# A change to a kernel

A Trainium2 kernel in Tile. Each change is traced through the code before it is run; then its result is given, and at the end why.

## The inputs

From the reference program:

~~~python
kernel_name = 'mk_seq_preln_d1_jaxref_r2_9c740d'
~~~

The reference program's inputs, by name, type and shape:

~~~text
L0_attn_x: float32 [8, 1024, 512]
L0_attn_W_DQ: float32 [512, 128]
L0_attn_W_UQ: float32 [128, 512]
L0_attn_W_QR: float32 [128, 256]
L0_attn_W_DKV: float32 [512, 128]
L0_attn_W_UK: float32 [128, 512]
L0_attn_W_UV: float32 [128, 512]
L0_attn_W_KR: float32 [512, 16]
L0_attn_W_O: float32 [512, 512]
L0_ffn_w_gate: float32 [1408, 512]
L0_ffn_w_up: float32 [1408, 512]
L0_ffn_w_down: float32 [512, 1408]
~~~

## The kernel

This version passes the check below.

~~~python
from collections import deque
from contextlib import ExitStack
import numpy as np
import concourse.bass as bass
import concourse.tile as tile
from concourse import mybir
from concourse.masks import make_identity
from concourse._compat import with_exitstack
F32 = mybir.dt.float32
U32 = mybir.dt.uint32
AF = mybir.ActivationFunctionType
ALU = mybir.AluOpType
AX = mybir.AxisListType
PSUM = bass.MemoryType.PSUM
P = 128
B, S, D = 8, 1024, 512
NH, DH, DR = 16, 32, 16
LAT = 128
FF = 1408
EPS = 1e-5
NQ = NH // 4
U = 512
NT = U // P
NDC = D // P
NFC = FF // P
BLK = 16
FCH = [(0, 512), (512, 512), (1024, 384)]
SM_SCALE = 1.0 / float(np.sqrt(np.float32(DH + DR)))
E_HI = float(np.exp(80.0 * SM_SCALE))
E_LO = float(np.exp(-80.0 * SM_SCALE))
EXP_MASK = 0x7F800000
MAGIC = 1.5 * 2.0**22
BELOW_ONE = 1.0 - 2.0**-24
@with_exitstack
def tile_mla_then_fp4_ffn(
    ctx: ExitStack,
    tc: tile.TileContext,
    x: bass.AP,
    w_dq: bass.AP,
    w_q: bass.AP,
    w_dkv: bass.AP,
    w_uk: bass.AP,
    w_uv: bass.AP,
    w_kr: bass.AP,
    w_o: bass.AP,
    w_gate: bass.AP,
    w_up: bass.AP,
    w_down: bass.AP,
    rope: bass.AP,
    fold: bass.AP,
    out: bass.AP,
):
    nc = tc.nc
    const = ctx.enter_context(tc.tile_pool(name="const", bufs=1))
    p1 = ctx.enter_context(tc.tile_pool(name="p1", bufs=1))
    p2 = ctx.enter_context(tc.tile_pool(name="p2", bufs=2))
    p3 = ctx.enter_context(tc.tile_pool(name="p3", bufs=3))
    p4 = ctx.enter_context(tc.tile_pool(name="p4", bufs=4))
    small = ctx.enter_context(tc.tile_pool(name="small", bufs=2))
    ps_sc = ctx.enter_context(tc.tile_pool(name="ps_sc", bufs=2, space=PSUM))
    ps_av = ctx.enter_context(tc.tile_pool(name="ps_av", bufs=1, space=PSUM))
    ps_t = ctx.enter_context(tc.tile_pool(name="ps_t", bufs=2, space=PSUM))
    ident = const.tile([P, P], F32, name="ident")
    make_identity(nc, ident)
    ones = const.tile([P, DH], F32, name="ones")
    nc.vector.memset(ones, 1.0)
    neg_half = const.tile([P, 1], F32, name="neg_half")
    nc.vector.memset(neg_half, -0.5)
    wdq = const.tile([P, NDC, LAT], F32, name="wdq")
    wdkv = const.tile([P, NDC, LAT], F32, name="wdkv")
    wkr = const.tile([P, NDC, 32], F32, name="wkr")
    wqc = const.tile([P, NH, DH], F32, name="wqc")
    wqr = const.tile([P, NH, DH], F32, name="wqr")
    wuk = const.tile([P, NH, DH], F32, name="wuk")
    wuv = const.tile([P, NH * DH], F32, name="wuv")
    wo = const.tile([P, NDC, D], F32, name="wo")
    rope_sb = const.tile([P, S], F32, name="rope_sb")
    fold_sb = const.tile([P, 4, 32], F32, name="fold_sb")
    wg_T = const.tile([P, NDC, FF], F32, name="wg_T")
    wu_T = const.tile([P, NDC, FF], F32, name="wu_T")
    wd_T = const.tile([P, NFC, D], F32, name="wd_T")
    def rows_of(u, t):
        b, hf = divmod(u, 2)
        r0 = hf * U + t * P
        return b, slice(r0, r0 + P)
    def load_x(u, t, pool, tag):
        b, rows = rows_of(u, t)
        xt = pool.tile([P, D], F32, tag=tag, name=f"{tag}_{u}_{t}")
        nc.sync.dma_start(out=xt, in_=x[b, rows, :])
        return xt
    ahead = {t: load_x(0, t, p2, "xl") for t in range(2)}
    nc.scalar.dma_start(out=wdkv, in_=w_dkv.rearrange("(c p) n -> p c n", p=P))
    nc.scalar.dma_start(out=wdq, in_=w_dq.rearrange("(c p) n -> p c n", p=P))
    nc.scalar.dma_start(out=wkr, in_=w_kr.rearrange("(c p) n -> p c n", p=P)[:, :, 32:64])
    for g in range(4):
        nc.scalar.dma_start(out=rope_sb[32 * g : 32 * g + 32, :], in_=rope[32:64, :])
        for k in range(4):
            nc.scalar.dma_start(out=fold_sb[32 * g : 32 * g + 32, k, :], in_=fold[32:64, 32:64])
    by_head = lambda w: w.rearrange("p (h n) -> p h n", n=64)
    nc.scalar.dma_start(out=wqc, in_=by_head(w_q)[:, :, 0:32])
    nc.scalar.dma_start(out=wqr, in_=by_head(w_q)[:, :, 32:64])
    nc.scalar.dma_start(out=wuk, in_=by_head(w_uk)[:, :, 0:32])
    nc.scalar.dma_start(out=wuv, in_=w_uv)
    nc.scalar.dma_start(out=wo, in_=w_o.rearrange("(c p) n -> p c n", p=P))
    def bank(name):
        return ps_t.tile([P, 512], F32, tag="t", name=name)
    def turn(src, dst, n):
        pt = bank("pt").rearrange("p (n k) -> p n k", k=P)
        for i in range(n):
            nc.tensor.transpose(pt[:, i, :], src[:, i * P : (i + 1) * P], ident)
        nc.scalar.copy(dst, pt[:, 0:n, :])
    def quantize(q, width):
        nb = width // BLK
        q3 = q.rearrange("p (b k) -> p b k", k=BLK)
        am = p1.tile([P, 88], F32, tag="am", name="am")[:, :nb]
        sc = p1.tile([P, 88], F32, tag="sc", name="sc")[:, :nb]
        rs = p1.tile([P, 88], F32, tag="rs", name="rs")[:, :nb]
        nc.vector.tensor_reduce(am, q3, AX.X, ALU.max, apply_absolute_value=True)
        nc.vector.tensor_scalar(sc, am, 1.0 / 6.0, None, ALU.mult)
        nc.vector.scalar_tensor_tensor(rs, sc, -4.0, am, ALU.mult, ALU.add)
        nc.vector.scalar_tensor_tensor(rs, sc, -2.0, rs, ALU.mult, ALU.add)
        nc.vector.scalar_tensor_tensor(sc, rs, 1.0 / 6.0, sc, ALU.mult, ALU.add)
        nc.vector.tensor_scalar(sc, sc, 1e-12, None, ALU.max)
        nc.vector.reciprocal(rs, sc)
        nc.vector.tensor_scalar(rs, rs, BELOW_ONE, None, ALU.mult)
        step = width if width <= 512 else width // 2
        for o in range(0, width, step):
            part, bl = q[:, o : o + step], slice(o // BLK, (o + step) // BLK)
            nbl = step // BLK
            part3 = part.rearrange("p (b k) -> p b k", k=BLK)
            m = p1.tile([P, FF // 2], F32, tag="m", name="m")[:, :step]
            nc.vector.tensor_tensor(
                part3, part3, rs[:, bl].unsqueeze(2).to_broadcast([P, nbl, BLK]), ALU.mult
            )
            nc.vector.tensor_scalar(
                m.bitcast(U32), part.bitcast(U32), EXP_MASK, None, ALU.bitwise_and
            )
            nc.vector.tensor_scalar(m, m, 1.0, MAGIC, ALU.max, ALU.mult)
            nc.vector.tensor_tensor(part, part, m, ALU.add)
            nc.vector.tensor_tensor(part, part, m, ALU.subtract)
            nc.vector.tensor_tensor(
                part3, part3, sc[:, bl].unsqueeze(2).to_broadcast([P, nbl, BLK]), ALU.mult
            )
    def weight_pieces():
        chunks = []
        for c in range(NFC):
            rows = slice(c * P, (c + 1) * P)
            chunks.append((w_gate[rows, :], wg_T[:, :, rows], D))
            chunks.append((w_up[rows, :], wu_T[:, :, rows], D))
        for c in range(NDC):
            rows = slice(c * P, (c + 1) * P)
            for off, width in FCH:
                f0 = off // P
                chunks.append(
                    (w_down[rows, off : off + width], wd_T[:, f0 : f0 + width // P, rows], width)
                )
        before = []
        def piece(chunk):
            if chunk is not None:
                src, dst, width = chunk
                raw = p2.tile([P, FF], F32, tag="h", name="wraw")[:, :width]
                nc.sync.dma_start(out=raw, in_=src)
                quantize(raw, width)
            if before:
                turn(*before.pop())
            if chunk is not None:
                before.append((raw, dst, width // P))
        return [(0.5, lambda c=c: piece(c)) for c in [*chunks, None]]
    def normed(src, dst):
        st = small.tile([P, 6], F32, tag="st", name="st")
        mv = small.tile([P, 2], F32, tag="mv", name="mv")
        ve = small.tile([P, 1], F32, tag="ve", name="ve")
        rstd = small.tile([P, 1], F32, tag="rstd", name="rstd")
        nc.vector.bn_stats(st, src)
        nc.vector.bn_aggr(mv, st)
        nc.vector.tensor_scalar(ve, mv[:, 1:2], EPS, None, ALU.add)
        nc.gpsimd.tensor_tensor(rstd, ve, neg_half, ALU.pow)
        nc.vector.tensor_scalar(dst, src, mv[:, 0:1], rstd, ALU.subtract, ALU.mult)
    proj = {}
    def project_pieces(u):
        hf = u % 2
        state = {}
        def norm(t):
            if t in ahead:
                xt = ahead.pop(t)
            else:
                xt = load_x(u, t, p2, "xl")
            normed(xt, xt)
            state[t] = xt
        def rows_turned(t):
            g, k = divmod(t, 2)
            if k == 0:
                state["xnT"] = p1.tile([P, NDC, 256], F32, tag="xnT", name=f"xnT_{u}_{g}")
            turn(state.pop(t), state["xnT"][:, :, k * P : (k + 1) * P], NDC)
        def latent(g):
            if g == 0:
                proj[u] = tuple(
                    pool.tile([P, U], F32, tag=tag, name=f"{tag}_{u}")
                    for pool, tag in ((p2, "cq"), (p2, "ckv"), (p3, "kr"))
                )
            cq, ckv, kr = proj[u]
            xnT = state["xnT"]
            cols = slice(g * 256, (g + 1) * 256)
            pr = bank("pr")
            for i in range(NDC):
                nc.tensor.matmul(
                    pr[32 * i : 32 * i + 32, :256],
                    lhsT=wkr[:, i, :],
                    rhs=xnT[:, i, :],
                    start=True,
                    stop=True,
                )
            krp = p1.tile([P, 256], F32, tag="krp", name="krp")
            tab = rope_sb[:, hf * U + g * 256 : hf * U + (g + 1) * 256]
            nc.vector.tensor_tensor(krp, pr[:, :256], tab, ALU.mult)
            for w, dst in ((wdkv, ckv), (wdq, cq)):
                pp = bank("pp")
                for i in range(NDC):
                    nc.tensor.matmul(
                        pp[:, :256],
                        lhsT=w[:, i, :],
                        rhs=xnT[:, i, :],
                        start=(i == 0),
                        stop=(i == NDC - 1),
                    )
                nc.scalar.copy(dst[:, cols], pp[:, :256])
            pf = bank("pf")
            nc.tensor.matmul(
                pf[:, :256], lhsT=fold_sb.rearrange("p a b -> p (a b)"), rhs=krp, start=True, stop=True
            )
            nc.scalar.copy(kr[:, cols], pf[:, :256])
        def piece(k):
            if k == 0:
                norm(0)
                norm(1)
            elif k in (1, 2):
                rows_turned(k - 1)
            elif k == 3:
                latent(0)
                norm(2)
                norm(3)
            elif k in (4, 5):
                rows_turned(k - 2)
            else:
                latent(1)
        cost = (0.0, 0.5, 0.5, 4.5, 0.5, 0.5, 4.5)
        return [(cost[k], lambda k=k: piece(k)) for k in range(7)]
    values = {}
    def project_v(u):
        _, ckv, _ = proj[u]
        v = p2.tile([P, NT, NH * DH], F32, tag="v", name=f"v_{u}")
        for t in range(NT):
            pv = bank("pv")
            nc.tensor.matmul(
                pv, lhsT=ckv[:, t * P : (t + 1) * P], rhs=wuv, start=True, stop=True
            )
            nc.scalar.copy(v[:, t, :], pv)
        values[u] = v
    keys = {}
    def project_quad(u, hq):
        b, hf = divmod(u, 2)
        cq, ckv, _ = proj[u]
        heads = slice(4 * hq, 4 * hq + 4)
        quad = lambda w: w[:, heads, :].rearrange("p h n -> p (h n)")
        pk = bank("pk")
        nc.tensor.matmul(pk, lhsT=quad(wuk), rhs=ckv, start=True, stop=True)
        if hf == 0:
            kT = p4.tile([P, U], F32, tag="kT0", name=f"kT0_{u}_{hq}")
        else:
            kT = p2.tile([P, U], F32, tag="kT1", name=f"kT1_{u}_{hq}")
        nc.scalar.copy(kT, pk)
        keys[u, hq] = kT
        pq = bank("pq")
        nc.tensor.matmul(pq, lhsT=quad(wqc), rhs=cq, start=True, stop=True)
        qc = p2.tile([P, U], F32, tag="qc", name=f"qc_{u}_{hq}")
        nc.scalar.copy(qc, pq)
        pr = bank("pqr")
        nc.tensor.matmul(pr, lhsT=quad(wqr), rhs=cq, start=True, stop=True)
        qr = p2.tile([P, U], F32, tag="qr", name=f"qr_{u}_{hq}")
        nc.vector.tensor_tensor(qr, pr, rope_sb[:, hf * U : (hf + 1) * U], ALU.mult)
        return qc, qr
    pending = deque()
    def flush(n):
        while len(pending) > n:
            pending.popleft()()
    def score_step(u, hq, j, qc, qr, acc, aT):
        b, hf = divmod(u, 2)
        first_q = max(0, j - 4 * hf)
        off = first_q * P
        uk = 2 * b + j // 4
        blk = slice((j % 4) * P, (j % 4 + 1) * P)
        pairs = [ps_sc.tile([P, 2, 512], F32, tag="sc", name="sc_ps") for _ in range(2)]
        for keys_T, q_T, begin in ((keys[uk, hq], qc, True), (proj[uk][2], qr, False)):
            for i in range(4):
                rows = slice(32 * i, 32 * i + 32)
                nc.tensor.matmul(
                    pairs[i // 2][:, i % 2, off:],
                    lhsT=keys_T[rows, blk],
                    rhs=q_T[rows, off:],
                    start=begin,
                    stop=not begin,
                    tile_position=(32 * i, 0),
                )
        weights = []
        for sc in pairs:
            pT = p4.tile([P, 2, 512], F32, tag="pT", name="pT")
            nc.scalar.activation(pT[:, :, off:], sc[:, :, off:], AF.Exp, scale=SM_SCALE)
            nc.vector.tensor_scalar(
                pT[:, :, off:], pT[:, :, off:], E_HI, E_LO, ALU.min, ALU.max
            )
            if j >= 4 * hf:
                diag = pT[:, :, off : off + P]
                nc.gpsimd.affine_select(
                    out=diag,
                    in_=diag,
                    pattern=[[0, 2], [1, P]],
                    compare_op=ALU.is_ge,
                    fill=0.0,
                    base=0,
                    channel_multiplier=-1,
                )
            weights.append(pT)
        last = j == 4 * hf + 3
        def weigh():
            v = values[uk]
            if j == 0:
                acc.extend(
                    ps_av.tile([P, U], F32, tag=tag, name=tag) for tag in ("num", "den")
                )
            num, den = acc
            for dst, own in ((num, True), (den, False)):
                for i in range(4):
                    h = 4 * hq + i
                    nc.tensor.matmul(
                        dst[32 * i : 32 * i + 32, off:],
                        lhsT=v[:, j % 4, h * DH : (h + 1) * DH] if own else ones,
                        rhs=weights[i // 2][:, i % 2, off:],
                        start=(j == 0),
                        stop=last,
                        skip_group_check=True,
                    )
            if last:
                rc = p1.tile([P, FF // 2], F32, tag="m", name="rc")[:, :U]
                nc.vector.reciprocal(rc, den)
                nc.vector.tensor_tensor(aT, num, rc, ALU.mult)
        pending.append(weigh)
    fillers = deque()
    quads = {}
    def attention(u):
        hf = u % 2
        nj = 4 * hf + 4
        widths = [U - max(0, j - 4 * hf) * P for j in range(nj)]
        whole, spent = NQ * sum(widths), 0
        total, gone = sum(c for c, _ in fillers), 0.0
        aTs = []
        for hq in range(NQ):
            qc, qr = quads.pop((u, hq))
            acc = []
            aT = p4.tile([P, U], F32, tag="aT", name=f"aT_{u}_{hq}")
            aTs.append(aT)
            for j in range(nj):
                score_step(u, hq, j, qc, qr, acc, aT)
                flush(1)
                if hq == 0 and j == 0:
                    project_v(u)
                if j == nj // 2 - 1 and hq + 1 < NQ:
                    quads[u, hq + 1] = project_quad(u, hq + 1)
                spent += widths[j]
                while fillers and gone * whole < total * spent:
                    c, run = fillers.popleft()
                    run()
                    gone += c
        return aTs
    def attention_out(u, t, aTs, xr):
        po = bank("po")
        for i in range(NQ):
            nc.tensor.matmul(
                po,
                lhsT=aTs[i][:, t * P : (t + 1) * P],
                rhs=wo[:, i, :],
                start=(i == 0),
                stop=(i == NQ - 1),
            )
        nc.vector.tensor_tensor(xr, po, xr, ALU.add)
    def ffn_pieces(u, aTs):
        xs, ys, hs = {}, {}, {}
        def out_proj(t):
            xs[t] = load_x(u, t, p4, "xr")
            attention_out(u, t, aTs, xs[t])
        def begin(t):
            y = p1.tile([P, D], F32, tag="y", name="y")
            normed(xs[t], y)
            quantize(y, D)
            ys[t] = y
        def hidden(t, w, off, width):
            pg = bank("pg")[:, :width]
            for i in range(NDC):
                nc.tensor.matmul(
                    pg,
                    lhsT=ys[t][:, i, :],
                    rhs=w[:, i, off : off + width],
                    start=(i == 0),
                    stop=(i == NDC - 1),
                )
            return pg
        def gate(t, k):
            if k == 0:
                yT = p1.tile([P, NDC, P], F32, tag="yT", name="yT")
                turn(ys[t], yT, NDC)
                ys[t] = yT
                hs[t] = p2.tile([P, FF], F32, tag="h", name="h")
            off, width = FCH[k]
            nc.scalar.copy(hs[t][:, off : off + width], hidden(t, wg_T, off, width))
            if k == 2:
                nc.scalar.activation(hs[t], hs[t], AF.Silu)
        def up(t, k):
            off, width = FCH[k]
            h = hs[t][:, off : off + width]
            nc.vector.tensor_tensor(h, hidden(t, wu_T, off, width), h, ALU.mult)
            if k == 2:
                quantize(hs[t], FF)
        def down(t):
            h = hs.pop(t)
            hT = p1.tile([P, NFC, P], F32, tag="hT", name="hT")
            for off, width in FCH:
                f0, n = off // P, width // P
                turn(h[:, off : off + width], hT[:, f0 : f0 + n, :], n)
            pd = bank("pd")
            for i in range(NFC):
                nc.tensor.matmul(
                    pd, lhsT=hT[:, i, :], rhs=wd_T[:, i, :], start=(i == 0), stop=(i == NFC - 1)
                )
            xt = xs.pop(t)
            nc.vector.tensor_tensor(xt, pd, xt, ALU.add)
            b, rows = rows_of(u, t)
            nc.sync.dma_start(out=out[b, rows, :], in_=xt)
        outs = [(1.8, lambda t=t: out_proj(t)) for t in range(NT)]
        outs.append((0.0, lambda: begin(0)))
        body = []
        for t in range(NT):
            for k in range(3):
                body.append((1.7 + (0.5 if k == 0 else 0.0), lambda t=t, k=k: gate(t, k)))
            if t + 1 < NT:
                body.append((0.0, lambda t=t: begin(t + 1)))
            for k in range(3):
                body.append((1.7, lambda t=t, k=k: up(t, k)))
            if t > 0:
                body.append((6.2, lambda t=t: down(t - 1)))
        return outs, body, [(6.2, lambda: down(NT - 1))]
    n_units = 2 * B
    def first_quad(u):
        quads[u, 0] = project_quad(u, 0)
    for _, run in project_pieces(0):
        run()
    first_quad(0)
    for u in range(n_units):
        more = u + 1 < n_units
        ahead_pieces = project_pieces(u + 1) if more else []
        next_quad = [(2.6, lambda u=u: first_quad(u + 1))] if more else []
        if u == 0:
            fillers.extend([*ahead_pieces, *next_quad, *weight_pieces()])
        else:
            outs, body, tail = ffn_pieces(u - 1, aTs)
            fillers.extend([*ahead_pieces[:4], *outs, *ahead_pieces[4:6], *body])
            fillers.extend([*ahead_pieces[6:], *next_quad, *tail])
        aTs = attention(u)
        while fillers:
            fillers.popleft()[1]()
    flush(0)
    outs, body, tail = ffn_pieces(n_units - 1, aTs)
    for _, run in [*outs, *body, *tail]:
        run()
def _rope_table():
    f = np.float32
    inv = f(10000.0) ** (-np.arange(0, DR, 2, dtype=f) / f(DR))
    ang = np.arange(S, dtype=f)[:, None] * inv.astype(f)
    cos, sin = np.cos(ang).T, np.sin(ang).T
    table = np.ones((2, 64, S), f)
    table[:, 32:48] = np.repeat(cos, 2, axis=0)
    table[:, 48:64:2] = -sin
    table[:, 49:64:2] = sin
    return np.ascontiguousarray(table.reshape(P, S))
def _fold():
    m = np.zeros((P, P), np.float32)
    for h in (32, 96):
        for i in range(DR):
            for r in (0, DR):
                for c in (0, DR):
                    m[h + r + i, h + c + i] = 1.0
    return m
def _swapped(w):
    r, n = w.shape
    return w.reshape(r, n // 2, 2)[:, :, ::-1].reshape(r, n)
def kernel(**inputs):
    import concourse.bacc as _bacc
    from concourse.bass_utils import run_bass_kernel_spmd as _run
    a = {k: np.asarray(v) for k, v in inputs.items()}
    w_qr, w_kr = a["L0_attn_W_QR"], a["L0_attn_W_KR"]
    heads = lambda w, d: w.reshape(LAT, NH, d)
    w_q = np.concatenate(
        [heads(a["L0_attn_W_UQ"], DH), heads(w_qr, DR), heads(_swapped(w_qr), DR)], axis=2
    ).reshape(LAT, NH * 64)
    uk = heads(a["L0_attn_W_UK"], DH)
    w_uk = np.concatenate([uk, np.zeros_like(uk)], axis=2).reshape(LAT, NH * 64)
    one = np.concatenate([np.zeros((D, 32), w_kr.dtype), w_kr, _swapped(w_kr)], axis=1)
    w_kr2 = np.concatenate([one, one], axis=1)
    given = [
        ("x", a["L0_attn_x"]),
        ("w_dq", a["L0_attn_W_DQ"]),
        ("w_q", w_q),
        ("w_dkv", a["L0_attn_W_DKV"]),
        ("w_uk", w_uk),
        ("w_uv", a["L0_attn_W_UV"]),
        ("w_kr", w_kr2),
        ("w_o", a["L0_attn_W_O"]),
        ("w_gate", a["L0_ffn_w_gate"]),
        ("w_up", a["L0_ffn_w_up"]),
        ("w_down", a["L0_ffn_w_down"]),
        ("rope", _rope_table()),
        ("fold", _fold()),
    ]
    nc = _bacc.Bacc("TRN2", target_bir_lowering=False, num_devices=1)
    arrays, args = {}, []
    for name, v in given:
        v = np.ascontiguousarray(v)
        arrays[f"in_{name}_dram"] = v
        args.append(
            nc.dram_tensor(
                f"in_{name}_dram", v.shape, mybir.dt.from_np(v.dtype), kind="ExternalInput"
            ).ap()
        )
    args.append(nc.dram_tensor("out_0_dram", (B, S, D), F32, kind="ExternalOutput").ap())
    with tile.TileContext(nc) as tc:
        tile_mla_then_fp4_ffn(tc, *args)
    r = _run(nc, [arrays], core_ids=[0])
    return r.results[0]["out_0_dram"]
~~~

## The check

Each version is built for the chip and then run in the instruction-level simulator with its race detector on. The run must end, and the outputs must be finite and agree with the reference within bounds. A version can fail by a data race, a semaphore race, a deadlock, NaN or inf, wrong values, a read of memory that it has not written, or a refusal by the build. The simulator fills memory that was never written with NaN and refuses most reads of bytes that still belong to an earlier tile. Tile gives a tile its slot at its first write; tiles of one tag take their slots in the order in which the code first writes them, while other ready work may be reordered; a deadlock over slots is found when the kernel is built. The race detector takes semaphore waits and drains, with what follows from them, as order. Queue order serves between TensorE's matmuls and transposes, except in the row-tile case below; on another engine it does not order a compute instruction's write after an earlier compute instruction's read, whatever the distance. It also counts as data races, when nothing orders them, two engines on one PSUM bank and 32-partition quadrant, reads included; two matmuls from different row tiles of one tiling mode into one bank and quadrant; and two Pool instructions in which different Q7 cores both read or both write the same 16 partitions, the cores being counted from each operand's start partition. A wait on an engine's compute instruction covers its earlier compute instructions. Most reads of SBUF or PSUM bytes last written under another tensor's name are refused, padding included.

## Change 1, to the kernel above

~~~diff
--- before.py
+++ after.py
@@ -57,9 +57,12 @@
     p3 = ctx.enter_context(tc.tile_pool(name="p3", bufs=3))
     p4 = ctx.enter_context(tc.tile_pool(name="p4", bufs=4))
     small = ctx.enter_context(tc.tile_pool(name="small", bufs=2))
-    ps_sc = ctx.enter_context(tc.tile_pool(name="ps_sc", bufs=2, space=PSUM))
+    ps_sc = ctx.enter_context(tc.tile_pool(name="ps_sc", bufs=1, space=PSUM))
     ps_av = ctx.enter_context(tc.tile_pool(name="ps_av", bufs=1, space=PSUM))
     ps_t = ctx.enter_context(tc.tile_pool(name="ps_t", bufs=2, space=PSUM))
+    dram = ctx.enter_context(
+        tc.tile_pool(name="dram", bufs=2 * B * NT, space=bass.MemoryType.DRAM)
+    )
     ident = const.tile([P, P], F32, name="ident")
     make_identity(nc, ident)
     ones = const.tile([P, DH], F32, name="ones")
@@ -88,7 +91,7 @@
         xt = pool.tile([P, D], F32, tag=tag, name=f"{tag}_{u}_{t}")
         nc.sync.dma_start(out=xt, in_=x[b, rows, :])
         return xt
-    ahead = {t: load_x(0, t, p2, "xl") for t in range(2)}
+    ahead = {t: load_x(0, t, p3, "xl") for t in range(2)}
     nc.scalar.dma_start(out=wdkv, in_=w_dkv.rearrange("(c p) n -> p c n", p=P))
     nc.scalar.dma_start(out=wdq, in_=w_dq.rearrange("(c p) n -> p c n", p=P))
     nc.scalar.dma_start(out=wkr, in_=w_kr.rearrange("(c p) n -> p c n", p=P)[:, :, 32:64])
@@ -184,7 +187,7 @@
             if t in ahead:
                 xt = ahead.pop(t)
             else:
-                xt = load_x(u, t, p2, "xl")
+                xt = load_x(u, t, p3, "xl")
             normed(xt, xt)
             state[t] = xt
         def rows_turned(t):
@@ -289,12 +292,12 @@
         off = first_q * P
         uk = 2 * b + j // 4
         blk = slice((j % 4) * P, (j % 4 + 1) * P)
-        pairs = [ps_sc.tile([P, 2, 512], F32, tag="sc", name="sc_ps") for _ in range(2)]
+        sc = ps_sc.tile([P, 4, 512], F32, tag="sc", name="sc_ps")
         for keys_T, q_T, begin in ((keys[uk, hq], qc, True), (proj[uk][2], qr, False)):
             for i in range(4):
                 rows = slice(32 * i, 32 * i + 32)
                 nc.tensor.matmul(
-                    pairs[i // 2][:, i % 2, off:],
+                    sc[:, i, off:],
                     lhsT=keys_T[rows, blk],
                     rhs=q_T[rows, off:],
                     start=begin,
@@ -302,9 +305,11 @@
                     tile_position=(32 * i, 0),
                 )
         weights = []
-        for sc in pairs:
+        for k in range(2):
             pT = p4.tile([P, 2, 512], F32, tag="pT", name="pT")
-            nc.scalar.activation(pT[:, :, off:], sc[:, :, off:], AF.Exp, scale=SM_SCALE)
+            nc.scalar.activation(
+                pT[:, :, off:], sc[:, 2 * k : 2 * k + 2, off:], AF.Exp, scale=SM_SCALE
+            )
             nc.vector.tensor_scalar(
                 pT[:, :, off:], pT[:, :, off:], E_HI, E_LO, ALU.min, ALU.max
             )
@@ -344,7 +349,7 @@
                 nc.vector.reciprocal(rc, den)
                 nc.vector.tensor_tensor(aT, num, rc, ALU.mult)
         pending.append(weigh)
-    fillers = deque()
+    fillers, urgent = deque(), deque()
     quads = {}
     def attention(u):
         hf = u % 2
@@ -365,13 +370,19 @@
                     project_v(u)
                 if j == nj // 2 - 1 and hq + 1 < NQ:
                     quads[u, hq + 1] = project_quad(u, hq + 1)
+                if hq == 0 and j > 0:
+                    for _ in range(1 if j < 3 else len(urgent)):
+                        if urgent:
+                            urgent.popleft()()
                 spent += widths[j]
                 while fillers and gone * whole < total * spent:
                     c, run = fillers.popleft()
                     run()
                     gone += c
         return aTs
-    def attention_out(u, t, aTs, xr):
+    mids = {}
+    def out_proj(u, t, aTs):
+        xt = load_x(u, t, p3, "xl")
         po = bank("po")
         for i in range(NQ):
             nc.tensor.matmul(
@@ -381,95 +392,123 @@
                 start=(i == 0),
                 stop=(i == NQ - 1),
             )
-        nc.vector.tensor_tensor(xr, po, xr, ALU.add)
-    def ffn_pieces(u, aTs):
-        xs, ys, hs = {}, {}, {}
-        def out_proj(t):
-            xs[t] = load_x(u, t, p4, "xr")
-            attention_out(u, t, aTs, xs[t])
-        def begin(t):
-            y = p1.tile([P, D], F32, tag="y", name="y")
-            normed(xs[t], y)
-            quantize(y, D)
-            ys[t] = y
-        def hidden(t, w, off, width):
-            pg = bank("pg")[:, :width]
-            for i in range(NDC):
-                nc.tensor.matmul(
-                    pg,
-                    lhsT=ys[t][:, i, :],
-                    rhs=w[:, i, off : off + width],
-                    start=(i == 0),
-                    stop=(i == NDC - 1),
-                )
-            return pg
-        def gate(t, k):
-            if k == 0:
-                yT = p1.tile([P, NDC, P], F32, tag="yT", name="yT")
-                turn(ys[t], yT, NDC)
-                ys[t] = yT
-                hs[t] = p2.tile([P, FF], F32, tag="h", name="h")
-            off, width = FCH[k]
-            nc.scalar.copy(hs[t][:, off : off + width], hidden(t, wg_T, off, width))
-            if k == 2:
-                nc.scalar.activation(hs[t], hs[t], AF.Silu)
-        def up(t, k):
-            off, width = FCH[k]
-            h = hs[t][:, off : off + width]
-            nc.vector.tensor_tensor(h, hidden(t, wu_T, off, width), h, ALU.mult)
-            if k == 2:
-                quantize(hs[t], FF)
-        def down(t):
-            h = hs.pop(t)
-            hT = p1.tile([P, NFC, P], F32, tag="hT", name="hT")
-            for off, width in FCH:
-                f0, n = off // P, width // P
-                turn(h[:, off : off + width], hT[:, f0 : f0 + n, :], n)
-            pd = bank("pd")
-            for i in range(NFC):
-                nc.tensor.matmul(
-                    pd, lhsT=hT[:, i, :], rhs=wd_T[:, i, :], start=(i == 0), stop=(i == NFC - 1)
-                )
-            xt = xs.pop(t)
-            nc.vector.tensor_tensor(xt, pd, xt, ALU.add)
-            b, rows = rows_of(u, t)
-            nc.sync.dma_start(out=out[b, rows, :], in_=xt)
-        outs = [(1.8, lambda t=t: out_proj(t)) for t in range(NT)]
-        outs.append((0.0, lambda: begin(0)))
-        body = []
-        for t in range(NT):
+        nc.vector.tensor_tensor(xt, po, xt, ALU.add)
+        mid = dram.tile([P, D], F32, tag="mid", name=f"mid_{u}_{t}")
+        nc.sync.dma_start(out=mid, in_=xt)
+        mids[u, t] = mid
+    tiles = [(u, t) for u in range(2 * B) for t in range(NT)]
+    xs, ys, hs = {}, {}, {}
+    def begin(n):
+        xr = p3.tile([P, D], F32, tag="xr", name=f"xr_{n}")
+        nc.sync.dma_start(out=xr, in_=mids.pop(tiles[n]))
+        y = p1.tile([P, D], F32, tag="y", name="y")
+        normed(xr, y)
+        quantize(y, D)
+        xs[n], ys[n] = xr, y
+    def hidden(n, w, off, width):
+        pg = bank("pg")[:, :width]
+        for i in range(NDC):
+            nc.tensor.matmul(
+                pg,
+                lhsT=ys[n][:, i, :],
+                rhs=w[:, i, off : off + width],
+                start=(i == 0),
+                stop=(i == NDC - 1),
+            )
+        return pg
+    def gate(n, k):
+        if k == 0:
+            yT = p1.tile([P, NDC, P], F32, tag="yT", name="yT")
+            turn(ys[n], yT, NDC)
+            ys[n] = yT
+            hs[n] = p2.tile([P, FF], F32, tag="h", name="h")
+        off, width = FCH[k]
+        nc.scalar.copy(hs[n][:, off : off + width], hidden(n, wg_T, off, width))
+        if k == 2:
+            nc.scalar.activation(hs[n], hs[n], AF.Silu)
+    def up(n, k):
+        off, width = FCH[k]
+        h = hs[n][:, off : off + width]
+        nc.vector.tensor_tensor(h, hidden(n, wu_T, off, width), h, ALU.mult)
+        if k == 2:
+            ys.pop(n)
+            quantize(hs[n], FF)
+    def down(n):
+        h = hs.pop(n)
+        hT = p1.tile([P, NFC, P], F32, tag="hT", name="hT")
+        for off, width in FCH:
+            f0, c = off // P, width // P
+            turn(h[:, off : off + width], hT[:, f0 : f0 + c, :], c)
+        pd = bank("pd")
+        for i in range(NFC):
+            nc.tensor.matmul(
+                pd, lhsT=hT[:, i, :], rhs=wd_T[:, i, :], start=(i == 0), stop=(i == NFC - 1)
+            )
+        xt = xs.pop(n)
+        nc.vector.tensor_tensor(xt, pd, xt, ALU.add)
+        u, t = tiles[n]
+        b, rows = rows_of(u, t)
+        nc.sync.dma_start(out=out[b, rows, :], in_=xt)
+    def ffn_pieces():
+        last = len(tiles) - 1
+        yield 0.0, 0, lambda: begin(0)
+        for n in range(last + 1):
             for k in range(3):
-                body.append((1.7 + (0.5 if k == 0 else 0.0), lambda t=t, k=k: gate(t, k)))
-            if t + 1 < NT:
-                body.append((0.0, lambda t=t: begin(t + 1)))
+                yield 2.2 if k == 0 else 1.7, n, lambda n=n, k=k: gate(n, k)
+            if n < last:
+                yield 0.0, n + 1, lambda n=n: begin(n + 1)
             for k in range(3):
-                body.append((1.7, lambda t=t, k=k: up(t, k)))
-            if t > 0:
-                body.append((6.2, lambda t=t: down(t - 1)))
-        return outs, body, [(6.2, lambda: down(NT - 1))]
+                yield 1.7, n, lambda n=n, k=k: up(n, k)
+            if n > 0:
+                yield 6.2, n, lambda n=n: down(n - 1)
+        yield 6.2, last, lambda: down(last)
+    ffn = deque(ffn_pieces())
     n_units = 2 * B
     def first_quad(u):
         quads[u, 0] = project_quad(u, 0)
+    def merged(own, other):
+        own, other = deque(own), deque(other)
+        whole = [max(1e-9, sum(c for c, _ in x)) for x in (own, other)]
+        gone = [0.0, 0.0]
+        while own or other:
+            k = 0 if own and (not other or gone[0] * whole[1] <= gone[1] * whole[0]) else 1
+            c, run = (own, other)[k].popleft()
+            gone[k] += c
+            yield c, run
+    FIRST = 2
+    weight_work = weight_pieces()
+    share = len(weight_work) // 3
     for _, run in project_pieces(0):
         run()
     first_quad(0)
     for u in range(n_units):
-        more = u + 1 < n_units
-        ahead_pieces = project_pieces(u + 1) if more else []
-        next_quad = [(2.6, lambda u=u: first_quad(u + 1))] if more else []
-        if u == 0:
-            fillers.extend([*ahead_pieces, *next_quad, *weight_pieces()])
+        if u > 0:
+            urgent.extend(lambda t=t, aTs=aTs: out_proj(u - 1, t, aTs) for t in range(NT))
+        own = []
+        ahead_pieces = project_pieces(u + 1) if u + 1 < n_units else []
+        own.extend(ahead_pieces[:4])
+        own.extend(ahead_pieces[4:])
+        if ahead_pieces:
+            own.append((2.6, lambda: first_quad(u + 1)))
+        if u < FIRST:
+            take = weight_work[:share] if u == 0 else weight_work[share:]
         else:
-            outs, body, tail = ffn_pieces(u - 1, aTs)
-            fillers.extend([*ahead_pieces[:4], *outs, *ahead_pieces[4:6], *body])
-            fillers.extend([*ahead_pieces[6:], *next_quad, *tail])
+            left = sum((13, 5)[v % 2 == 0] for v in range(u, n_units))
+            budget = sum(c for c, _, _ in ffn) * (13, 5)[u % 2 == 0] / left
+            take = []
+            while ffn and budget > 0 and ffn[0][1] < NT * (u - 1):
+                c, _, run = ffn.popleft()
+                budget -= c
+                take.append((c, run))
+        fillers.extend(merged(own, take))
         aTs = attention(u)
         while fillers:
             fillers.popleft()[1]()
     flush(0)
-    outs, body, tail = ffn_pieces(n_units - 1, aTs)
-    for _, run in [*outs, *body, *tail]:
-        run()
+    for t in range(NT):
+        out_proj(n_units - 1, t, aTs)
+    while ffn:
+        ffn.popleft()[2]()
 def _rope_table():
     f = np.float32
     inv = f(10000.0) ** (-np.arange(0, DR, 2, dtype=f) / f(DR))
~~~

### Trace

1. The hunks, in order.
 - `ps_sc` goes from `bufs=2` to `bufs=1`. A new `dram` pool gets `bufs=2 * B * NT`.
 - Tag `xl` moves from `p2` to `p3` (`ahead`, `norm`).
 - `score_step` uses one PSUM tile `[P, 4, 512]` instead of two `[P, 2, 512]`, and the exp reads `sc[:, 2 * k : 2 * k + 2, off:]`.
 - A deque `urgent` is added and drained in `attention`.
 - `out_proj` loads into `xl` and stores its sum to DRAM tag `mid`.
 - `begin` reloads the sum into `xr` (`p3`, was `p4`). The FFN pieces are indexed by global tile `n`.
 - `merged`, a budget and `FIRST` spread the weight and FFN work over the units.

2. PSUM space. A `sc` tile is 4 × 2 KiB, which is 4 banks, in one slot. Before it was 2 slots of 2 banks. `num` and `den` take 2 banks and tag `t` takes 2, so 8 of 8 are used. Each matmul writes `sc[:, i, off:]`, at most 512 fp32 and so within bank i.

3. Do row tiles meet in one bank? Row tile i is `tile_position=(32 * i, 0)` and writes bank i in both the content and the rope round, so no two row tiles share a bank. `start=begin` clears only its own bank's bits, and the second round accumulates there. Does the next step's matmul meet the exp of this one? With one slot, the next `sc` tile needs the release of the old one, which depends on both activations. Overlap is lost, but the order is kept. Both activations directly follow the matmuls in program order, so the single slot makes no cycle.

4. SBUF space. `xl` grows from 2 to 3 slots of 2 KiB and `xr` shrinks from 4 to 3. The net change is zero. `mid` lies in DRAM, with `bufs` 16·4 = 64 for 64 tiles, and none is reused.

5. `urgent`. For u > 0 four closures are queued. With nj = 4: at hq 0, j = 1 runs one, j = 2 runs one, and j = 3 runs `len(urgent)` = 2. With nj = 8 all four are also gone after j = 3. The closure reads `u - 1` late, but it runs inside the same iteration. `aTs=aTs` is bound while `extend` consumes the generator, before `aTs = attention(u)`.

6. Are the four `aT` tiles complete when `out_proj` reads them? The last `weigh` of unit u-1 is pending when `attention(u)` starts. At hq 0, j = 0 the second closure is appended and `flush(1)` runs the old one, which writes `aT_{u-1}_3`. `out_proj` starts at j = 1. Is a slot overwritten first? `aT` has 4 slots. `aT_u_0` is first written by the `weigh` of j = nj-1, run by the flush at hq 1, j = 0 and so after the j = 3 urgent calls. Both directions close.

7. `xl` slots. `norm(0)` and `norm(1)` hold two tiles until `rows_turned`. `norm(2)` and `norm(3)` come only after `rows_turned(1)`, so at most two are held. Each `out_proj` takes a third and finishes with `nc.sync.dma_start(out=mid, in_=xt)`. Could the second `out_proj` wait on a normed tile whose reader comes later? Slots come from a free pool, so it takes the one freed by the first. Three slots suffice.

8. The DRAM round trip. `mids[u, t] = mid` is set by `out_proj`, and `in_=mids.pop(tiles[n])` reads it. The Trainium skill's DMA page says that one queue does not order two DMAs and that the second must wait on the first's completion semaphore. `mid` is a pool tile, so Tile records the read after write and emits that wait. Does `begin(n)` precede the store in the code? The guard is `ffn[0][1] < NT * (u - 1)`. At u = 2 only n < 4 is taken, which is unit 0, stored during unit 1. At u = 15 it is n < 56, units 0 to 13. `begin(n + 1)` is tagged n + 1, so the guard covers it. The rest runs after the last `out_proj` calls. No KeyError and no read before the write.

9. FFN slots by hand. Tile n-1 still owns `xr` and `h` while tile n is gated. `begin(n+1)` makes the third `xr` (n-1, n, n+1), and `down(n-1)` then frees one before `begin(n+2)`: 3 slots. `h` holds n-1 and n, and `down(n-1)` comes before `gate(n+1, 0)`: 2 slots. `y` for n+1 is written after `turn(ys[n], ...)` in `gate(n, 0)`. `yT` for n is last read in `up(n, 2)`, before `gate(n+1, 0)`. `ys.pop(n)` follows that use.

10. Weight pieces. There are 22 + 12 chunks plus the closing None, 35 items. `share` = 11, so unit 0 runs 11 and unit 1 runs 24. `before` carries one raw tile over the boundary, two `h` slots at most. Nothing else uses `h` before unit 2. Fillers are drained at each unit's end, so `wg_T`, `wu_T` and `wd_T` are complete in program order before `begin(0)`.

11. Does `first_quad(u + 1)` now run too early for tag `qc` or `qr` (2 slots)? If it came before `project_quad(u, 3)`, a third tile would have to wait for a slot while `qc(u, 2)` still has readers to come. In `merged`, own work costs 11.0 before the 2.6 entry, out of 13.6. The entry is picked only when the other list has reached at least the same share, 0.809, or is empty. The filler loop therefore reaches it only when spent / whole exceeds 0.809, which is inside hq 3 (0.75 onward). By then `qc(u, 2)` has no later readers. The project tiles `cq`, `ckv` (2 slots) and `kr` (3 slots) for u+1 replace those of u-1 and u-2, whose readers are already in the code. `kT0` for an even u+1 replaces that of (u-1, hq 0), last read at hq 0.

12. `merged` itself. If own is empty, k = 1 and the other list is nonempty. If other is empty, k = 0. If both are present, either popleft is legal. `whole` has a 1e-9 floor. At u = 15 own is empty and the list is just `take`.

13. Budget at u = 2: each tile costs 2.2 + 3.4 + 5.1 + 6.2 = 16.9, about 1082 in all, and 5/126 of it is 43, below the four allowed tiles. No list is skipped, because popleft keeps the order. Stopping between pieces leaves `xs`, `ys` and `hs` alive, which are shared dictionaries now, so the next unit continues from them.

14. Values. `out_proj` adds `po` to x and stores fp32 exactly, `begin` reloads it, and `down` adds `pd` and writes `out[b, rows, :]` with `u, t = tiles[n]`. The arithmetic is the same as before. The `u` inside `down` is local and does not rebind the loop's u.

15. Weighing. No fault was met. The riskiest new access is the read of `mid` by `begin`, closed by the guard `ffn[0][1] < NT * (u - 1)` with the tracked DRAM tile. Next is the order of `xl` slots, closed by the three slots against two normed tiles and one projection tile. The forecast is that the version passes.

Verdict before the run: it passes the check (chance of passing: 89 in 100).

### Result

The version passed the check. It also gave the right result on a Trainium2 chip.

## Why change 1 passed

A near version deadlocked:

~~~text
DeadlockException: Deadlock detected!
Tile num_1673 (needed by I-1675, InstMatmult from kernel.py::339) is waiting for a slot of tag 'num' (without tag= or offset=, a tile's tag is its name) of pool 'ps_av' (bufs=1); all of that tag's slots are held by num_1250.
Tile wraw_1732 (needed by I-1733, InstDMACopy from kernel.py::165) is waiting for a slot of tag 'h' of pool 'p2' (bufs=2); all of that tag's slots are held by wraw_1622, wraw_1706.
Tile aT_1_0_1134 (needed by I-1621, InstTensorTensor from kernel.py::350) is waiting for a slot of tag 'aT' of pool 'p4' (bufs=4); all of that tag's slots are held by aT_0_0_263, aT_0_1_485, aT_0_2_768, aT_0_3_912.
[cut]
~~~

From that version to this one:

~~~diff
--- before.py
+++ after.py
@@ -350,5 +350,5 @@
                 nc.vector.tensor_tensor(aT, num, rc, ALU.mult)
         pending.append(weigh)
-    fillers = deque()
+    fillers, urgent = deque(), deque()
     quads = {}
     def attention(u):
@@ -371,4 +371,8 @@
                 if j == nj // 2 - 1 and hq + 1 < NQ:
                     quads[u, hq + 1] = project_quad(u, hq + 1)
+                if hq == 0 and j > 0:
+                    for _ in range(1 if j < 3 else len(urgent)):
+                        if urgent:
+                            urgent.popleft()()
                 spent += widths[j]
                 while fillers and gone * whole < total * spent:
@@ -479,9 +483,9 @@
     first_quad(0)
     for u in range(n_units):
+        if u > 0:
+            urgent.extend(lambda t=t, aTs=aTs: out_proj(u - 1, t, aTs) for t in range(NT))
         own = []
         ahead_pieces = project_pieces(u + 1) if u + 1 < n_units else []
         own.extend(ahead_pieces[:4])
-        if u > 0:
-            own.extend((1.8, lambda t=t, aTs=aTs: out_proj(u - 1, t, aTs)) for t in range(NT))
         own.extend(ahead_pieces[4:])
         if ahead_pieces:
~~~

The easiest place to break was the life of tag `aT`: pool `p4`, `bufs=4`, with all four slots held by the previous unit's tiles. The new unit's `aT` is first written by the `weigh` of hq 0, j = nj-1, which `flush(1)` runs at hq 1, j = 0. Placing every `out_proj` of the old unit before that in the code is enough to keep this wait out of a cycle. The urgent loop under `if hq == 0 and j > 0:` runs one, one and two of them at j = 1, 2 and 3, so all four reads precede the write even when nj = 4.

The near version put the `out_proj` calls at 1.8 each into `own`, paced by `merged` and the filler loop. At u = 1 the first could start only at 5.5/20.8 = 0.26 of the list and the last at 10.9/20.8 = 0.52, while hq 0 ends at 0.25. The message shows the result: `aT_1_0_1134` waits for a slot held by `aT_0_0_263` and the three others. `num_1673` waits on `num_1250`, whose reader is that blocked multiply. The `wraw_1732` wait is likely a consequence. The deciding rule, first-write slot order per tag, comes from the stated check; the cycle comes from code and message.

The trace in hindsight. The forecast was right. Step 6 decided it, with step 5's count: four calls are gone after j = 3, and the new `aT` is first written by the flush at hq 1, j = 0. Recounted and correct: 8 PSUM banks, 35 weight items split 11 and 24, 11.0/13.6 = 0.809, 16.9 per tile, 5/126 giving about 43, and n < 56 at u = 15. Step 15 names the `mid` read and `xl` as riskiest, while the near run shows the tight place was `aT`, which step 6 had already closed. The pass settles the doubts over the single `sc` slot, the `xl` slots and the `mid` reload for the build and simulator; the stated chip run also gave the right result.

To carry over. When work that reads a rotating tag is moved into a paced queue, find the code position of the tag's next first write and check that the last old reader is always issued before it, at the shortest loop and for every pacing share.
